# A change to a kernel

A Trainium2 kernel in Tile for eight cores. Each change is traced through the code before it is run; then its result is given, and at the end why.

## The inputs

From the reference program:

~~~python
kernel_name = 'mk_conv_preact_d2_conv_nchw64_r2_238195'
~~~

The reference program's inputs, by name, type and shape, before any split over the cores:

~~~text
x: bfloat16 [4, 32, 128, 128]
L0_conv_W_in: bfloat16 [255, 32]
L0_conv_W_dw: bfloat16 [85, 1, 3, 3]
L0_conv_fft_weight: bfloat16 [85, 1, 1, 8, 5]
L0_conv_W_out: bfloat16 [32, 85]
L1_conv_W_in: bfloat16 [255, 32]
L1_conv_W_dw: bfloat16 [85, 1, 3, 3]
L1_conv_fft_weight: bfloat16 [85, 1, 1, 8, 5]
L1_conv_W_out: bfloat16 [32, 85]
~~~

## The kernel

This version passes the check below. Lines that stand in the diff are not repeated here, as marked.

~~~python
import numpy as np
import ml_dtypes
import concourse.bass as bass
import concourse.tile as tile
from contextlib import ExitStack
from concourse import mybir
from concourse.libnrt import get_dma_mask_from_physical, logical_to_physical_core_id, PhysicalAddress
BF = mybir.dt.bfloat16
F32 = mybir.dt.float32
U32 = mybir.dt.uint32
# ... lines 11 to 23 stand in the diff
    for v in range(5):
        for u in range(8):
            if v in (0, 4):
                if u > 4:
                    continue
                ids = [(u, v)] if u in (0, 4) else [(u, v), (8 - u, v)]
            else:
                ids = [(u, v)]
            ph = 2 * np.pi * (u * hh + v * ww) / 8
            c, s = np.cos(ph), np.sin(ph)
            for b in ((c,) if (v in (0, 4) and u in (0, 4)) else (c, s)):
                rows.append((b / np.linalg.norm(b)).reshape(64))
                widx.append(ids)
    F = np.array(rows)
    assert F.shape == (64, 64) and np.allclose(F @ F.T, np.eye(64))
    S = np.zeros((40, 64))
    for f, ids in enumerate(widx):
        for (u, v) in ids:
            S[u * 5 + v, f] += 1.0 / len(ids)
    return F, S
def _consts():
    F, S = _dft()
    A = np.zeros((8, 2, 8, 2, 64))
    for p in range(2):
        A[:, p, :, p, :] = F.reshape(64, 8, 8).transpose(1, 2, 0)
    A = A.reshape(128, 128)
    cb = np.zeros((128, 512))
    cb[:, 0:128] = np.eye(128)
    cb[:, 128:256] = A
    cb[:, 256:384] = A.T
# ... lines 54 to 67 stand in the diff
    pa = PhysicalAddress.from_phys(phys, node_id=arm.node_id_4)
    return dict(pid=pa.pnc, routing_id=pa.rid, dma_engine_mask=get_dma_mask_from_physical(arm.pa.phys, phys))
def _engines(mask):
# ... lines 71 to 368 stand in the diff
~~~

## The check

Each version is built for the chip and then run in the instruction-level simulator with its race detector on. The run must end, and the outputs must be finite and agree with the reference within bounds. A version can fail by a data race, a semaphore race, a deadlock, NaN or inf, wrong values, a read of memory that it has not written, or a refusal by the build. The simulator fills memory that was never written with NaN and refuses most reads of bytes that still belong to an earlier tile. Tile gives a tile its slot at its first write; tiles of one tag take their slots in the order in which the code first writes them, while other ready work may be reordered; a deadlock over slots is found when the kernel is built. The race detector takes semaphore waits and drains, with what follows from them, as order. Queue order serves between TensorE's matmuls and transposes, except in the row-tile case below; on another engine it does not order a compute instruction's write after an earlier compute instruction's read, whatever the distance. It also counts as data races, when nothing orders them, two engines on one PSUM bank and 32-partition quadrant, reads included; two matmuls from different row tiles of one tiling mode into one bank and quadrant; and two Pool instructions in which different Q7 cores both read or both write the same 16 partitions, the cores being counted from each operand's start partition. A wait on an engine's compute instruction covers its earlier compute instructions. Most reads of SBUF or PSUM bytes last written under another tensor's name are refused, padding included.

## Change 1, to the kernel above

~~~diff
--- before.py
+++ after.py
@@ -11,13 +11,9 @@
 AF = mybir.ActivationFunctionType
 ALU = mybir.AluOpType
 HID, DIM = 85, 32
-BASE = 4
-L = BASE + 66 * 128 + 4
 GN_EPS = 1e-5
-SHIFT = (-1, 0, 1)
-ORDER = (3, 0, 1, 2)
 def input_shard_spec():
-    return {"x": (("core_a", "core_b"), None, None, None)}
+    return {"x": (("core_a", "core_b"), None, "hbm", None)}
 def _dft():
     rows, widx = [], []
     hh, ww = np.meshgrid(np.arange(8), np.arange(8), indexing="ij")
@@ -54,14 +50,8 @@
     cb[0:40, 384:448] = S
     cb[0:40, 448:512] = S
     k = np.arange(128)
-    cf = np.zeros((128, 132), np.float32)
-    cf[:, 0:128] = k[:, None] % 32 == k[None, :] % 32
-    cf[:, 128:132] = k[:, None] // 32 == np.arange(4)[None, :]
-    msk = np.zeros((8, 128, 2), np.float32)
-    for r in range(8):
-        msk[r, :, 0] = r % 2
-        msk[r, :, 1] = 1 - r % 2
-    return cb.astype(ml_dtypes.bfloat16), cf, msk
+    cf = (k[:, None] % 32 == k[None, :] % 32).astype(np.float32) / 16384.0
+    return cb.astype(ml_dtypes.bfloat16), cf
 def _peer(arm, r):
     me = arm.logical
     phys = logical_to_physical_core_id(me - me % 8 + r, arm.node_id_4)
@@ -71,298 +61,321 @@
     return bin(mask).count("1")
 def kernel(tc, ins, outs):
     nc = tc.nc
-    cb_np, cf_np, msk_np = _consts()
+    cb_np, cf_np = _consts()
     cb_d = nc.inline_tensor(cb_np, name="cb")
     cf_d = nc.inline_tensor(cf_np, name="cf")
-    msk_d = nc.inline_tensor(msk_np, name="msk")
     x, out = ins["x"], outs[0]
-    pid = nc.sync.partition_id()
-    h = pid % 2
-    POOL = [mybir.EngineType.Pool]
+    ET = mybir.EngineType
     GROUPS = [list(range(8))]
     with ExitStack() as es:
         pool = es.enter_context(tc.sbuf_pool(name="c", bufs=1))
-        work = es.enter_context(tc.sbuf_pool(name="w", bufs=2))
-        psG = es.enter_context(tc.psum_pool(name="pg", bufs=1))
-        psV = es.enter_context(tc.psum_pool(name="pv", bufs=3))
-        psE = es.enter_context(tc.psum_pool(name="pe", bufs=1))
+        work = es.enter_context(tc.sbuf_pool(name="w", bufs=4))
+        psA = es.enter_context(tc.psum_pool(name="pa", bufs=4))
+        psB = es.enter_context(tc.psum_pool(name="pb", bufs=4))
         dram = es.enter_context(tc.tile_pool(name="d", bufs=1, space=bass.MemoryType.DRAM))
-        XC = [pool.tile([128, L], BF, name=f"XC{l}") for l in range(2)]
-        HX = [pool.tile([128, 2, 136], BF, name=f"HX{l}") for l in range(2)]
-        XS = [pool.tile([128, 4, 512], BF, name=f"XS{l}") for l in range(2)]
-        XH = [pool.tile([128, 4, 4, 128], BF, name=f"XH{l}") for l in range(2)]
-        XB0 = pool.tile([128, 4, 512], BF, name="XB0")
-        XB1 = pool.tile([128, 4, 512], BF, name="XB1")
-        xo = pool.tile([128, 2048], BF, name="xo")
+        es.enter_context(tc.manual_schedule(engines={ET.PE, ET.Activation, ET.DVE}))
+        XB0 = pool.tile([128, 2, 1024], BF, name="XB0")
+        XP = [pool.tile([128, 18, 130], BF, name=f"XP{l}") for l in range(2)]
+        XS = [pool.tile([128, 2, 2, 512], BF, name=f"XS{l}") for l in range(2)]
+        XH = [pool.tile([128, 2, 2, 4, 128], BF, name=f"XH{l}") for l in range(2)]
+        HX = [pool.tile([128, 128], BF, name=f"HX{l}") for l in range(2)]
+        st = [pool.tile([128, 2, n], F32, name=f"st{n}") for n in (2, 4)]
+        sx = [pool.tile([128, 2, n], F32, name=f"sx{n}") for n in (2, 4)]
         X2 = pool.tile([128, 4, 512], BF, name="X2")
-        obuf = dram.tile([4, DIM, 128, 128], BF, name="obuf")
+        obuf = [dram.tile([4, DIM, 2, 4, 512], BF, name=f"obuf{q}") for q in range(4)]
         cb = pool.tile([128, 512], BF, name="cbs")
-        cf = pool.tile([128, 132], F32, name="cfs")
+        comb = pool.tile([128, 128], F32, name="cfs")
         msk = pool.tile([128, 2], F32, name="msks")
-        half = x[0, :, bass.ds(h * 64, 64), :]
-        other = x[0, :, bass.ds((1 - h) * 64, 64), :]
-        for j in range(4):
-            k2, hh = j // 2, j % 2
-            nc.sync.dma_start(out=XB0[32 * j:32 * j + 32, :, :].rearrange("c k (r w) -> c (k r) w", w=64),
-                              in_=half[:, 32 * k2:32 * k2 + 32, 64 * hh:64 * hh + 64])
-        nc.sync.dma_start(out=xo[:], in_=other.rearrange("c (q r) w -> q c (r w)", q=4))
+        mhalf = pool.tile([128, 1], F32, name="mhalf")
+        for kr in range(2):
+            nc.sync.dma_start(out=XB0[:, kr, :], in_=x[0, :, :, :].rearrange("c (j k r) w -> k j c (r w)", j=4, k=2)[kr])
         nc.scalar.dma_start(out=cb[:], in_=cb_d[:])
-        nc.scalar.dma_start(out=cf[:], in_=cf_d[:])
-        nc.sync.dma_start(out=msk[:], in_=msk_d[bass.ds(pid, 1), :, :].rearrange("o p f -> (o p) f"))
+        def load(l, q):
+            W_in, W_dw, W_ff, W_out = (ins[f"L{l}_conv_{n}"] for n in ("W_in", "W_dw", "fft_weight", "W_out"))
+            win = pool.tile([HID, 3, DIM], BF, name=f"win{l}")
+            q.dma_start(out=win[:], in_=W_in[:, :].rearrange("(t o) c -> o t c", t=3))
+            wdw = pool.tile([HID, 9], BF, name=f"wdw{l}")
+            q.dma_start(out=wdw[:], in_=W_dw[:, :, :, :].rearrange("o u a b -> o (u a b)"))
+            wff = pool.tile([HID, 40], BF, name=f"wff{l}")
+            q.dma_start(out=wff[:], in_=W_ff[:, :, :, :, :].rearrange("o u t a b -> o (u t a b)"))
+            wou = pool.tile([DIM, HID], BF, name=f"wou{l}")
+            q.dma_start(out=wou[:], in_=W_out[:, :])
+            return win, wdw, wff, wou
+        raw0 = load(0, nc.scalar)
+        nc.sync.dma_start(out=comb[:], in_=cf_d[:])
+        rows_j = x[0, :, :, :].rearrange("c (j r) w -> r j c w", j=4)
+        nc.sync.dma_start(out=XP[0][32:128, 0, 1:129], in_=rows_j[15, 0:3])
+        nc.sync.dma_start(out=XP[0][0:96, 17, 1:129], in_=rows_j[0, 1:4])
+        raw1 = load(1, nc.sync)
         for l in range(2):
             nc.gpsimd.memset(HX[l][:].bitcast(U32), 0)
-            nc.gpsimd.memset(XC[l][96:128, :].bitcast(U32), 0)
-        for g in range(3):
-            d = BASE - SHIFT[g]
-            nc.sync.dma_start(out=XC[0][32 * g:32 * g + 32, d + 128:d + 65 * 128], in_=half.rearrange("c r w -> c (r w)"))
-        for g in range(3):
-            d = BASE - SHIFT[g]
-            nc.sync.dma_start(out=HX[0][32 * g:32 * g + 32, :, d:d + 128], in_=x[0, :, 63:65, :])
+        nc.gpsimd.memset(mhalf[:], -0.5)
         I, A, AT, E = cb[:, 0:128], cb[:, 128:256], cb[:, 256:384], cb[0:40, 384:512]
-        comb, bdm = cf[:, 0:128], cf[:, 128:132]
-        def weights(l):
-            W_in, W_dw, W_ff, W_out = (ins[f"L{l}_conv_{n}"] for n in ("W_in", "W_dw", "fft_weight", "W_out"))
-            win = pool.tile([HID, 3, DIM], BF, name=f"win{l}")
-            nc.scalar.dma_start(out=win[:], in_=W_in[:, :].rearrange("(t o) c -> o t c", t=3))
-            wdw = pool.tile([HID, 9], BF, name=f"wdw{l}")
-            nc.scalar.dma_start(out=wdw[:], in_=W_dw[:, :, :, :].rearrange("o u a b -> o (u a b)"))
-            wff = pool.tile([HID, 40], BF, name=f"wff{l}")
-            nc.scalar.dma_start(out=wff[:], in_=W_ff[:, :, :, :, :].rearrange("o u t a b -> o (u t a b)"))
-            wou = pool.tile([DIM, HID], BF, name=f"wou{l}")
-            nc.scalar.dma_start(out=wou[:], in_=W_out[:, :])
-            stg = pool.tile([HID, 5, 128], BF, name=f"stg{l}")
-            nc.gpsimd.memset(stg[:, 0:3, 96:128], 0.0)
-            for dy in range(3):
-                nc.vector.tensor_tensor(
-                    out=stg[:, dy, 0:96].rearrange("o (d c) -> o d c", d=3),
-                    in0=win[:, 0, :].unsqueeze(1).broadcast_to([HID, 3, DIM]),
-                    in1=wdw[:, 3 * dy:3 * dy + 3].unsqueeze(2).broadcast_to([HID, 3, DIM]), op=ALU.mult)
+        def bank(p=None):
+            return psB.tile([128, 512], F32, name="b")
+        def expand(l, raw):
+            win, wdw, _, _ = raw
+            rep = pool.tile([HID, 3, 4, DIM], BF, name=f"rep{l}")
+            nc.gpsimd.tensor_copy(out=rep[:], in_=win[:].unsqueeze(2).broadcast_to([HID, 3, 4, DIM]))
+            dia = pool.tile([HID, 9, HID], BF, name=f"dia{l}")
+            nc.gpsimd.tensor_tensor(out=dia[:], in0=I[0:HID, 0:HID].unsqueeze(1).broadcast_to([HID, 9, HID]),
+                                    in1=wdw[:].unsqueeze(2).broadcast_to([HID, 9, HID]), op=ALU.mult)
+            return rep, dia
+        def weights(l, raw, exp):
+            _, _, wff, wou = raw
+            rep, dia = exp
+            lt = [rep[:, t].rearrange("o g c -> o (g c)") for t in range(3)]
+            r = {}
+            pt = bank()
             for t in range(2):
-                nc.vector.tensor_copy(out=stg[:, 3 + t, :].rearrange("o (g c) -> o g c", g=4),
-                                      in_=win[:, 1 + t, :].unsqueeze(1).broadcast_to([HID, 4, DIM]))
-            r = {}
-            r["wc"] = pool.tile([128, 3, HID], F32, name=f"wc{l}")
-            pt = psV.tile([128, 512], F32, name="cv")
-            for dy in range(3):
-                nc.tensor.matmul(pt[:, HID * dy:HID * dy + HID], stg[:, dy, :], I[0:HID, 0:HID], start=True, stop=True)
-            nc.scalar.activation(out=r["wc"][:], in_=pt[:, 0:3 * HID].rearrange("p (d o) -> p d o", d=3), func=AF.Copy)
-            pt = psV.tile([128, 512], F32, name="cv")
-            for t in range(2):
-                nc.tensor.matmul(pt[:, HID * t:HID * t + HID], stg[:, 3 + t, :], I[0:HID, 0:HID], start=True, stop=True)
+                nc.tensor.matmul(pt[:, HID * t:HID * t + HID], lt[1 + t], I[0:HID, 0:HID], start=True, stop=True)
             nc.tensor.matmul(pt[0:HID, 200:200 + DIM], wou[:], I[0:DIM, 0:DIM], start=True, stop=True)
             nc.tensor.matmul(pt[0:40, 240:240 + HID], wff[:], I[0:HID, 0:HID], start=True, stop=True)
-            r["wf"] = pool.tile([128, 4, HID], F32, name=f"wf{l}")
-            nc.vector.tensor_tensor(out=r["wf"][:], in0=pt[:, 0:HID].unsqueeze(1).broadcast_to([128, 4, HID]),
-                                    in1=bdm.unsqueeze(2).broadcast_to([128, 4, HID]), op=ALU.mult)
-            r["wg"] = pool.tile([128, HID], F32, name=f"wg{l}")
-            nc.scalar.activation(out=r["wg"][:], in_=pt[:, HID:2 * HID], func=AF.Copy)
+            r["wfg"] = pool.tile([128, 2, HID], F32, name=f"wfg{l}")
+            nc.scalar.activation(out=r["wfg"][:], in_=pt[:, 0:2 * HID].rearrange("p (t o) -> p t o", t=2), func=AF.Copy)
+            wft = pool.tile([40, HID], BF, name=f"wft{l}")
+            nc.vector.tensor_copy(out=wft[:], in_=pt[0:40, 240:240 + HID])
             r["wo"] = pool.tile([HID, DIM], BF, name=f"wo{l}")
             nc.vector.tensor_copy(out=r["wo"][:], in_=pt[0:HID, 200:200 + DIM])
-            wft = pool.tile([40, HID], BF, name=f"wft{l}")
-            nc.vector.tensor_copy(out=wft[:], in_=pt[0:40, 240:240 + HID])
-            pt = psV.tile([128, 512], F32, name="cv")
+            r["wc"] = pool.tile([128, 9, HID], F32, name=f"wc{l}")
+            for t0, n in ((0, 6), (6, 3)):
+                pt = bank()
+                nc.tensor.matmul(pt[:, 0:n * HID], lt[0], dia[:, t0:t0 + n].rearrange("o t k -> o (t k)"), start=True, stop=True)
+                nc.scalar.activation(out=r["wc"][:, t0:t0 + n], in_=pt[:, 0:n * HID].rearrange("p (t o) -> p t o", o=HID), func=AF.Copy)
+            pt = bank()
             nc.tensor.matmul(pt[:, 0:HID], E, wft[:], start=True, stop=True)
             r["wr"] = pool.tile([128, HID], F32, name=f"wr{l}")
-            nc.scalar.activation(out=r["wr"][:], in_=pt[:, 0:HID], func=AF.Copy)
+            nc.vector.tensor_copy(out=r["wr"][:], in_=pt[:, 0:HID])
             r["dc"] = pool.tile([HID, 1], F32, name=f"dc{l}")
             nc.vector.tensor_copy(out=r["dc"][:], in_=wff[:, 0:1])
             return r
-        mhalf = pool.tile([128, 1], F32, name="mhalf")
-        nc.gpsimd.memset(mhalf[:], -0.5)
-        def mean_ex2(st, name):
-            mv = pool.tile([128, 2], F32, name="mv" + name)
-            nc.vector.bn_aggr(out=mv[:], in_=st[:].rearrange("p k s -> p (k s)"))
-            sums = pool.tile([128, 2], F32, name="sm" + name)
-            nc.vector.tensor_copy(out=sums[:, 0:1], in_=mv[:, 0:1])
-            nc.vector.scalar_tensor_tensor(out=sums[:, 1:2], in0=mv[:, 0:1], scalar=mv[:, 0:1], in1=mv[:, 1:2], op0=ALU.mult, op1=ALU.add)
-            return sums
-        def affine(l, w, sums, inv_n):
-            ps = psE.tile([128, 512], F32, name="e1")
-            for i, s_ in enumerate(sums):
-                nc.tensor.matmul(ps[:, 0:2], comb, s_[:], start=(i == 0), stop=(i == len(sums) - 1))
+        def exchange(l, edges):
+            n = 2 + 2 * l
+            with tc.collective(replica_groups=GROUPS, shared_outs=[sx[l][:], HX[l][:]], sems=2, stream=f"pair{l}") as cc:
+                for arm in tc.SwitchCoreId([ET.Pool]):
+                    rank = arm.logical % 8
+                    t = _peer(arm, rank ^ 1)
+                    e = _engines(t["dma_engine_mask"])
+                    if l == 0:
+                        nc.gpsimd.memset(msk[:, 0:1], float(rank % 2))
+                        nc.gpsimd.memset(msk[:, 1:2], float(1 - rank % 2))
+                    for src, dst in edges(rank % 2):
+                        cc.remote_dma(dst, src, remote_sem=cc.sems[0], **t)
+                    cc.remote_dma(sx[l][:], st[l][:], remote_sem=cc.sems[1], **t)
+                    cc.wait_inc(cc.sems[1], e, acquire=[sx[l][:]])
+                    cc.wait_inc(cc.sems[0], len(edges(rank % 2)) * e, acquire=[HX[l][:]])
+        def affine(l, w):
+            n = 2 + 2 * l
+            ps = bank()
+            nc.tensor.matmul(ps[:, 0:2 * n], comb[:], st[l][:].rearrange("p a n -> p (a n)"), start=True, stop=False)
+            nc.tensor.matmul(ps[:, 0:2 * n], comb[:], sx[l][:].rearrange("p a n -> p (a n)"), start=False, stop=True)
             m = pool.tile([128, 2], F32, name=f"mm{l}")
-            nc.vector.tensor_scalar(out=m[:], in0=ps[:, 0:2], scalar1=inv_n, scalar2=None, op0=ALU.mult)
+            nc.vector.tensor_reduce(out=m[:], in_=ps[:, 0:2 * n].rearrange("p (a n) -> p a n", a=2), axis=mybir.AxisListType.X, op=ALU.add)
             v = pool.tile([128, 2], F32, name=f"vv{l}")
-            nc.vector.scalar_tensor_tensor(out=v[:, 0:1], in0=m[:, 0:1], scalar=m[:, 0:1], in1=m[:, 1:2], op0=ALU.mult, op1=ALU.subtract)
-            nc.vector.tensor_scalar(out=v[:, 1:2], in0=v[:, 0:1], scalar1=-1.0, scalar2=0.0, op0=ALU.mult, op1=ALU.max)
-            nc.vector.tensor_scalar(out=v[:, 1:2], in0=v[:, 1:2], scalar1=GN_EPS, scalar2=None, op0=ALU.add)
+            nc.vector.scalar_tensor_tensor(out=v[:, 0:1], in0=m[:, 0:1], scalar=m[:, 0:1], in1=m[:, 1:2], op0=ALU.mult, op1=ALU.subtract, reverse1=True)
+            nc.vector.tensor_scalar(out=v[:, 1:2], in0=v[:, 0:1], scalar1=0.0, scalar2=GN_EPS, op0=ALU.max, op1=ALU.add)
             s = pool.tile([128, 1], F32, name=f"sc{l}")
             nc.gpsimd.tensor_tensor(out=s[:], in0=v[:, 1:2], in1=mhalf[:], op=ALU.pow)
-            wf = pool.tile([128, 4, HID], BF, name=f"wfe{l}")
-            nc.vector.tensor_scalar(out=wf[:], in0=w["wf"][:], scalar1=s[:], scalar2=None, op0=ALU.mult)
+            mhl = pool.tile([128, 2], BF, name=f"mhl{l}")
+            nc.vector.tensor_scalar(out=mhl[:, 0:1], in0=m[:, 0:1], scalar1=-1.0, scalar2=None, op0=ALU.mult)
+            nc.vector.scalar_tensor_tensor(out=mhl[:, 1:2], in0=m[:, 0:1], scalar=-1.0, in1=mhl[:, 0:1], op0=ALU.mult, op1=ALU.subtract)
             wg = pool.tile([128, HID], BF, name=f"wge{l}")
-            nc.scalar.activation(out=wg[:], in_=w["wg"][:], func=AF.Copy, scale=s[:])
-            wc = pool.tile([128, 3, HID], BF, name=f"wce{l}")
-            nc.scalar.activation(out=wc[:], in_=w["wc"][:], func=AF.Copy, scale=s[:])
-            mm = pool.tile([128, 2], F32, name=f"mp{l}")
-            nc.vector.tensor_tensor(out=mm[:], in0=m[:, 0:1].broadcast_to([128, 2]), in1=msk[:], op=ALU.mult)
-            for i, slot in ((0, 0), (1, 65)):
-                nc.vector.tensor_scalar(out=XC[l][0:96, BASE + 128 * slot:BASE + 128 * slot + 128], in0=HX[l][0:96, i, BASE:BASE + 128],
-                                        scalar1=msk[0:96, i:i + 1], scalar2=mm[0:96, 1 - i:2 - i], op0=ALU.mult, op1=ALU.add)
-            xv = XC[l][:, BASE:BASE + 66 * 128].rearrange("p (r w) -> p r w", w=128)
-            for p0, c0 in ((0, 0), (64, 127)):
-                nc.vector.tensor_copy(out=xv[p0:p0 + 32, :, c0:c0 + 1], in_=m[p0:p0 + 32, 0:1].unsqueeze(1).broadcast_to([32, 66, 1]))
-            mhl = pool.tile([128, 2], BF, name=f"mhl{l}")
-            nc.vector.tensor_copy(out=mhl[:, 0:1], in_=m[:, 0:1])
-            nc.vector.tensor_tensor(out=mhl[:, 1:2], in0=m[:, 0:1], in1=mhl[:, 0:1], op=ALU.subtract)
-            pb = psE.tile([128, 512], F32, name="e1")
-            nc.tensor.matmul(pb[0:HID, 0:2], wg[0:32, :], mhl[0:32, :], start=True, stop=True)
-            nc.tensor.matmul(pb[0:HID, 2:4], wf[0:32, 0, :], mhl[0:32, :], start=True, stop=True)
-            for dy in range(3):
-                nc.tensor.matmul(pb[0:HID, 4:6], wc[:, dy, :], mhl[:], start=(dy == 0), stop=(dy == 2))
-            bb = pool.tile([HID, 6], F32, name=f"bb{l}")
-            nc.vector.tensor_scalar(out=bb[:], in0=pb[0:HID, 0:6], scalar1=-1.0, scalar2=None, op0=ALU.mult)
-            b3 = pool.tile([HID, 3], F32, name=f"b3{l}")
-            nc.vector.tensor_tensor(out=b3[:], in0=bb[:].rearrange("p (a b) -> p a b", b=2)[:, :, 0],
-                                    in1=bb[:].rearrange("p (a b) -> p a b", b=2)[:, :, 1], op=ALU.add)
-            bc = pool.tile([HID, 1], F32, name=f"bc{l}")
-            nc.vector.scalar_tensor_tensor(out=bc[:], in0=b3[:, 1:2], scalar=w["dc"][:], in1=b3[:, 2:3], op0=ALU.mult, op1=ALU.add)
-            return dict(w, wfe=wf, wge=wg, wce=wc, bg=b3[:, 0:1], bc=bc)
-        def transform(l, kk):
-            p0 = psV.tile([128, 512], F32, name="cv")
+            nc.scalar.activation(out=wg[:], in_=w["wfg"][:, 1], func=AF.Copy, scale=s[:])
+            wf = pool.tile([128, HID], BF, name=f"wfe{l}")
+            nc.vector.tensor_scalar(out=wf[:], in0=w["wfg"][:, 0], scalar1=s[:], scalar2=None, op0=ALU.mult)
+            wc = pool.tile([128, 9, HID], BF, name=f"wce{l}")
+            nc.scalar.activation(out=wc[:, 0:4], in_=w["wc"][:, 0:4], func=AF.Copy, scale=s[:])
+            nc.vector.tensor_scalar(out=wc[:, 4:9], in0=w["wc"][:, 4:9], scalar1=s[:], scalar2=None, op0=ALU.mult)
+            mp = pool.tile([128, 2], F32, name=f"mp{l}")
+            nc.gpsimd.tensor_tensor(out=mp[:], in0=m[:, 0:1].broadcast_to([128, 2]), in1=msk[:], op=ALU.mult)
+            for i, p0, row in ((0, 0, 0), (1, 96, 17)):
+                nc.gpsimd.tensor_scalar(out=XP[l][p0:p0 + 32, row, 1:129], in0=HX[l][p0:p0 + 32, :],
+                                        scalar1=msk[p0:p0 + 32, i:i + 1], scalar2=mp[p0:p0 + 32, 1 - i:2 - i], op0=ALU.mult, op1=ALU.add)
+            nc.gpsimd.tensor_copy(out=XP[l][:, :, 0:130:129], in_=m[:, 0:1].unsqueeze(1).broadcast_to([128, 18, 2]))
+            return dict(w, wfe=wf, wge=wg, wce=wc, mhl=mhl, m=m)
+        def gate_bias(l, w):
+            pb = psA.tile([128, 512], F32, name="cv")
+            for i in range(2):
+                nc.tensor.matmul(pb[0:HID, 0:1], w["wge"][0:32, :], w["mhl"][0:32, i:i + 1], start=(i == 0), stop=(i == 1), tile_position=(0, 0))
+            w["bg"] = pool.tile([HID, 1], F32, name=f"bg{l}")
+            nc.vector.tensor_copy(out=w["bg"][:], in_=pb[0:HID, 0:1])
+        def conv_bias(l, w):
+            pb = psA.tile([128, 512], F32, name="cv")
+            for i in range(2):
+                nc.tensor.matmul(pb[0:HID, 0:1], w["wfe"][0:32, :], w["mhl"][0:32, i:i + 1], start=(i == 0), stop=(i == 1), tile_position=(0, 0))
+            for t in range(9):
+                for i in range(2):
+                    nc.tensor.matmul(pb[0:HID, 1:2], w["wce"][0:32, t, :], w["mhl"][0:32, i:i + 1],
+                                     start=(t == 0 and i == 0), stop=(t == 8 and i == 1), tile_position=(0, 0))
+            w["bc"] = pool.tile([HID, 1], F32, name=f"bc{l}")
+            pc = pool.tile([HID, 2], F32, name=f"pc{l}")
+            nc.vector.tensor_copy(out=pc[:], in_=pb[0:HID, 0:2])
+            nc.vector.scalar_tensor_tensor(out=w["bc"][:], in0=pc[:, 0:1], scalar=w["dc"][:], in1=pc[:, 1:2], op0=ALU.mult, op1=ALU.add)
+        def transform(l, kr, hh):
+            p0 = bank()
             for s in range(4):
-                nc.tensor.matmul(p0[:, 128 * s:128 * s + 128], XS[l][:, kk, 128 * s:128 * s + 128], I, start=True, stop=True)
+                nc.tensor.matmul(p0[:, 128 * s:128 * s + 128], XS[l][:, kr, hh, 128 * s:128 * s + 128], I, start=True, stop=True)
             xt = work.tile([128, 4, 128], BF, name="xt")
             nc.scalar.activation(out=xt[:].rearrange("p s n -> p (s n)"), in_=p0[:], func=AF.Copy)
-            p1 = psV.tile([128, 512], F32, name="cv")
+            p1 = bank()
             for s in range(4):
                 nc.tensor.matmul(p1[:, 128 * s:128 * s + 128], xt[:, s, :], A, start=True, stop=True)
-            nc.scalar.activation(out=XH[l][:, kk].rearrange("p s n -> p (s n)"), in_=p1[:], func=AF.Copy)
-        def mix(l, w, kk):
+            nc.scalar.activation(out=XH[l][:, kr, hh].rearrange("p s n -> p (s n)"), in_=p1[:], func=AF.Copy)
+        def mix(l, w, kr, hh):
+            pts = [bank() for _ in range(4)]
+            for s in range(4):
+                for j in range(4):
+                    nc.tensor.matmul(pts[j][:, HID * s:HID * s + HID], XH[l][32 * j:32 * j + 32, kr, hh, s, :], w["wfe"][32 * j:32 * j + 32, :],
+                                     start=True, stop=True, tile_position=(32 * j, 0))
             v2 = work.tile([128, 4, 4, HID], BF, name="v2")
-            for s in range(4):
-                pt = psE.tile([128, 512], F32, name="e1")
-                nc.tensor.matmul(pt[:, 0:4 * HID], XH[l][:, kk, s, :], w["wfe"][:].rearrange("p j o -> p (j o)"), start=True, stop=True)
-                nc.vector.tensor_tensor(out=v2[:, s], in0=pt[:, 0:4 * HID].rearrange("p (j o) -> p j o", j=4),
+            for j in range(4):
+                nc.vector.tensor_tensor(out=v2[:, j], in0=pts[j][:, 0:4 * HID].rearrange("p (s o) -> p s o", s=4),
                                         in1=w["wr"][:].unsqueeze(1).broadcast_to([128, 4, HID]), op=ALU.mult)
             return v2
-        def gate(l, w, kk):
-            gt = psG.tile([128, 4, 512], F32, name="gt")
-            for j in range(4):
-                nc.tensor.matmul(gt[0:HID, j, :], w["wge"][32 * j:32 * j + 32, :], XS[l][32 * j:32 * j + 32, kk, :],
-                                 start=True, stop=True, tile_position=(32 * j, 0))
-            ge = work.tile([HID, 4, 512], BF, name="ge")
-            for i in range(2):
-                nc.scalar.activation(out=ge[:, 2 * i:2 * i + 2, :], in_=gt[0:HID, 2 * i:2 * i + 2, :], func=AF.Gelu, bias=w["bg"])
-            return ge
-        def conv(l, w, kk, v2, ge):
-            xv = XC[l][:, BASE:BASE + 66 * 128].rearrange("p (r s w) -> p s r w", s=8, w=16)
+        def gate(l, w, g, ge, pair):
+            a, b = g
+            pts = {j: bank() for j in pair}
+            for j in pair:
+                P = slice(32 * j, 32 * j + 32)
+                rhs = XS[0][P, a, b, :] if l == 0 else XP[1][P, 1 + 8 * a + 4 * b:5 + 8 * a + 4 * b, 1:129]
+                o = pts[j][0:HID, :] if l == 0 else pts[j][0:HID, :].rearrange("p (r w) -> p r w", w=128)
+                nc.tensor.matmul(o, w["wge"][P, :], rhs, start=True, stop=True, tile_position=(32 * j, 0))
+            for j in pair:
+                nc.scalar.activation(out=ge[:, j, :], in_=pts[j][0:HID, :], func=AF.Gelu, bias=w["bg"][:])
+        def conv(l, w, g, cvs, taps):
+            a, b = g
+            for t in taps:
+                dy, dx = t // 3, t % 3
+                for j in range(4):
+                    P = slice(32 * j, 32 * j + 32)
+                    if l == 0:
+                        rhs = XP[0][P, 8 * a + dy:8 * a + dy + 8, 64 * b + dx:64 * b + dx + 64].rearrange("p r (s w) -> p s r w", w=16)
+                        o = cvs[j][0:HID, :].rearrange("p (s r w) -> p s r w", s=4, w=16)
+                    else:
+                        rhs = XP[1][P, 8 * a + 4 * b + dy:8 * a + 4 * b + dy + 4, dx:dx + 128]
+                        o = cvs[j][0:HID, :].rearrange("p (r w) -> p r w", w=128)
+                    nc.tensor.matmul(o, w["wce"][P, t, :], rhs, start=(t == 0), stop=False, tile_position=(32 * j, 0))
+        def inverse(l, w, g, cvs, v2s, ge):
+            a, b = g
             fu = work.tile([HID, 4, 512], BF, name="fu")
             for j in range(4):
-                k, hh = 4 * (j // 2) + kk, j % 2
-                cv = psV.tile([128, 512], F32, name="cv")
-                cvv = cv[0:HID, :].rearrange("p (s r w) -> p s r w", s=4, w=16)
-                for dy in range(3):
-                    nc.tensor.matmul(cvv, w["wce"][:, dy, :], xv[:, 4 * hh:4 * hh + 4, 8 * k + dy:8 * k + dy + 8, :],
-                                     start=(dy == 0), stop=False)
-                for s in range(4):
-                    nc.tensor.matmul(cv[0:HID, 128 * s:128 * s + 128], v2[:, s, j, :], AT, start=False, stop=(s == 3))
-                nc.vector.scalar_tensor_tensor(out=fu[:, j, :], in0=cv[0:HID, :], scalar=w["bc"][:], in1=ge[:, j, :], op0=ALU.add, op1=ALU.mult)
+                if l == 0:
+                    for s in range(4):
+                        nc.tensor.matmul(cvs[j][0:HID, 128 * s:128 * s + 128], v2s[0][:, j, s, :], AT, start=False, stop=(s == 3))
+                else:
+                    o = cvs[j][0:HID, :].rearrange("p (r s w) -> p s r w", s=8, w=16)
+                    for s in range(8):
+                        nc.tensor.matmul(o[:, s], v2s[s // 4][:, j, s % 4, :], AT[:, 64 * b:64 * b + 64], start=False, stop=(s == 7))
+                if j % 2 == 0:
+                    nc.vector.scalar_tensor_tensor(out=fu[:, j, :], in0=cvs[j][0:HID, :], scalar=w["bc"][:], in1=ge[:, j, :], op0=ALU.add, op1=ALU.mult)
+                else:
+                    tm = work.tile([HID, 512], BF, name="tm")
+                    nc.scalar.activation(out=tm[:], in_=cvs[j][0:HID, :], func=AF.Identity, bias=w["bc"][:])
+                    nc.vector.tensor_tensor(out=fu[:, j, :], in0=tm[:], in1=ge[:, j, :], op=ALU.mult)
             return fu
-        st1 = pool.tile([128, 4, 6], F32, name="st1")
-        def finish0(w, kk, fu):
-            po = psV.tile([128, 512], F32, name="cv")
+        def wout(l, w, q, g, fu):
+            a, b = g
+            po = bank()
             for j in range(4):
                 nc.tensor.matmul(po[32 * j:32 * j + 32, :], w["wo"][:], fu[:, j, :], start=True, stop=True, tile_position=(0, 32 * j))
-            nc.vector.tensor_tensor(out=XS[1][:, kk, :], in0=po[:], in1=XS[0][:, kk, :], op=ALU.add)
-            nc.gpsimd.tensor_copy(out=XB1[:, kk, :].rearrange("p (r s w) -> p s r w", s=4, w=16),
-                                  in_=XS[1][:, kk, :].rearrange("p (s r w) -> p s r w", s=4, w=16))
-            nc.vector.bn_stats(out=st1[:, kk, :], in_=XS[1][:, kk, :])
-            for j in range(4):
-                k2, hh = j // 2, j % 2
-                for g in range(3):
-                    d = BASE - SHIFT[g]
-                    row = 1 + 32 * k2 + 8 * kk
-                    dst = XC[1][32 * g:32 * g + 32, d:d + 66 * 128].rearrange("p (r w) -> p r w", w=128) if d + 66 * 128 <= L else None
-                    nc.sync.dma_start(out=dst[:, row:row + 8, 64 * hh:64 * hh + 64],
-                                      in_=XB1[32 * j:32 * j + 32, kk, :].rearrange("p (r w) -> p r w", w=64))
-        def finish1(w, kk, fu):
-            po = psV.tile([128, 512], F32, name="cv")
-            for j in range(4):
-                k2, rh = j // 2, j % 2
-                nc.tensor.matmul(po[32 * j:32 * j + 32, :].rearrange("p (r s w) -> p r s w", r=4, s=8), w["wo"][:],
-                                 fu[:, 2 * k2:2 * k2 + 2, :].rearrange("p h (s r w) -> p r (h s) w", s=4, w=16)[:, 4 * rh:4 * rh + 4],
-                                 start=True, stop=False, tile_position=(0, 32 * j))
-                for hh in range(2):
-                    jj = 2 * k2 + hh
-                    nc.tensor.matmul(po[32 * j:32 * j + 32, :].rearrange("p (r h s w) -> p r h s w", r=4, h=2, s=4)[:, :, hh],
-                                     I[:, 32 * jj:32 * jj + 32],
-                                     XS[1][:, kk, :].rearrange("p (s r w) -> p r s w", s=4, w=16)[:, 4 * rh:4 * rh + 4],
-                                     start=False, stop=(hh == 1), tile_position=(0, 32 * j))
-            nc.scalar.activation(out=X2[:, kk, :], in_=po[:], func=AF.Copy)
-        w0 = weights(0)
-        st0 = pool.tile([128, 8, 6], F32, name="st0")
-        for kk in range(4):
-            nc.vector.bn_stats(out=st0[:, kk, :], in_=XB0[:, kk, :])
-        for kk in ORDER:
-            nc.gpsimd.tensor_copy(out=XS[0][:, kk, :].rearrange("p (s r w) -> p s r w", s=4, w=16),
-                                  in_=XB0[:, kk, :].rearrange("p (r s w) -> p s r w", s=4, w=16))
-        for kk in range(4):
-            nc.vector.bn_stats(out=st0[:, 4 + kk, :], in_=xo[:, 512 * kk:512 * kk + 512])
-        for kk in ORDER:
-            transform(0, kk)
-        w0 = affine(0, w0, [mean_ex2(st0, "0")], 0.25)
-        def layer(l, w, finish):
+            if l == 0:
+                nc.vector.scalar_tensor_tensor(out=XS[1][:, a, b, :], in0=po[:], scalar=1.0, in1=XS[0][:, a, b, :], op0=ALU.mult, op1=ALU.add,
+                                               accum_out=st[1][:, 0, q:q + 1])
+                jk = work.tile([128, 512], BF, name="jk")
+                nc.scalar.activation(out=jk[:], in_=XS[1][:, a, b, :], func=AF.Square, accum_out=st[1][:, 1, q:q + 1])
+                strips = XS[1][:, a, b, :].rearrange("p (s r w) -> p r s w", s=4, w=16)
+                nc.gpsimd.tensor_copy(out=XP[1][:, 1 + 8 * a:9 + 8 * a, 1 + 64 * b:65 + 64 * b].rearrange("p r (s w) -> p r s w", w=16), in_=strips)
+                if a == 0:
+                    nc.sync.dma_start(out=XP[1][0:96, 17, 1 + 64 * b:65 + 64 * b], in_=strips[32:128, 0])
+                else:
+                    nc.sync.dma_start(out=XP[1][32:128, 0, 1 + 64 * b:65 + 64 * b], in_=strips[0:96, 7])
+            else:
+                nc.vector.tensor_tensor(out=X2[:, q, :].rearrange("p (r w) -> p r w", w=128), in0=po[:].rearrange("p (r w) -> p r w", w=128),
+                                        in1=XP[1][:, 1 + 8 * a + 4 * b:5 + 8 * a + 4 * b, 1:129], op=ALU.add)
+                nc.sync.dma_start(out=out[0, :, 0:64, :].rearrange("c (j q r) w -> q j c (r w)", j=4, q=4)[q], in_=X2[:, q, :])
+        G = ((0, 0), (0, 1), (1, 0), (1, 1))
+        def layer(l, w, fill, tail):
+            new = lambda n: work.tile([HID, 4, 512], BF, name=n)
+            ge = new("ge")
+            gate(l, w, G[0], ge, (0, 1))
+            gate_bias_done = None
+            v2 = {}
+            v2[0] = mix(l, w, *G[0])
+            gate(l, w, G[0], ge, (2, 3))
+            if l == 1:
+                v2[1] = mix(l, w, *G[1])
+            conv_bias(l, w)
             prev = None
-            for kk in ORDER:
-                ge = gate(l, w, kk)
-                v2 = mix(l, w, kk)
-                fu = conv(l, w, kk, v2, ge)
-                finish(w, kk, fu)
-                if l == 0:
-                    if prev is not None:
-                        transform(1, prev)
-                    prev = kk
-            if l == 0:
-                transform(1, prev)
-        layer(0, w0, finish0)
-        w1 = weights(1)
-        sums1 = mean_ex2(st1, "1")
-        sxr = pool.tile([128, 2], F32, name="sxr")
-        hx = HX[1]
-        with tc.collective(replica_groups=GROUPS, shared_outs=[sxr[:], hx[:]], sems=2, stream="pair") as cc:
-            for arm in tc.SwitchCoreId(POOL):
-                rank = arm.logical % 8
-                t = _peer(arm, rank ^ 1)
-                n = _engines(t["dma_engine_mask"])
-                kk, k2, r, slot = (3, 1, 7, 0) if rank % 2 == 0 else (0, 0, 0, 1)
-                for hh in range(2):
-                    j = 2 * k2 + hh
-                    for g in range(3):
-                        d = BASE - SHIFT[g] + 64 * hh
-                        cc.remote_dma(hx[32 * g:32 * g + 32, slot, d:d + 64], XB1[32 * j:32 * j + 32, kk, 64 * r:64 * r + 64],
-                                      remote_sem=cc.sems[0], **t)
-                cc.remote_dma(sxr[:], sums1[:], remote_sem=cc.sems[1], **t)
-                cc.wait_inc(cc.sems[0], 6 * n, acquire=[hx[:]])
-                cc.wait_inc(cc.sems[1], n, acquire=[sxr[:]])
-        w1 = affine(1, w1, [sums1, sxr], 0.125)
-        layer(1, w1, finish1)
-        def rows(b, hf, kk):
-            v = obuf[b].rearrange("c (f k g t r) w -> f g k t c (r w)", f=2, k=2, g=4, t=2)
-            return v[hf, kk]
-        with tc.collective(replica_groups=GROUPS, shared_outs=[obuf[:]], sems=4, stream="gather") as cc:
-            for arm in tc.SwitchCoreId(POOL):
+            for q, g in enumerate(G):
+                nxt = q + 1 < 4
+                k = q + 1 + l
+                if k < 4:
+                    v2[k] = mix(l, w, *G[k])
+                cvs = [psA.tile([128, 512], F32, name="cv") for _ in range(4)]
+                conv(l, w, g, cvs, range(0, 4))
+                if nxt:
+                    gn = new("ge")
+                    gate(l, w, G[q + 1], gn, (0, 1))
+                conv(l, w, g, cvs, range(4, 7))
+                if nxt:
+                    gate(l, w, G[q + 1], gn, (2, 3))
+                conv(l, w, g, cvs, range(7, 9))
+                fu = inverse(l, w, g, cvs, [v2[q]] if l == 0 else [v2[2 * g[0]], v2[2 * g[0] + 1]], ge)
+                if prev is not None:
+                    wout(l, w, q - 1, G[q - 1], prev)
+                for f in fill[q]:
+                    f()
+                prev = fu
+                if nxt:
+                    ge = gn
+            wout(l, w, 3, G[3], prev)
+            for f in tail:
+                f()
+        exp0 = expand(0, raw0)
+        for kr in range(2):
+            jk = work.tile([128, 1024], BF, name="jq")
+            nc.scalar.activation(out=jk[:], in_=XB0[:, kr, :], func=AF.Square, accum_out=st[0][:, 1, kr:kr + 1])
+            nc.vector.tensor_copy(out=XS[0][:, kr].rearrange("p h (s r w) -> p r (h s) w", s=4, w=16),
+                                  in_=XB0[:, kr, :].rearrange("p (r s w) -> p r s w", s=8, w=16))
+            jk = work.tile([128, 1024], BF, name="jr")
+            nc.vector.tensor_scalar(out=jk[:], in0=XB0[:, kr, :], scalar1=1.0, scalar2=0.0, op0=ALU.mult, op1=ALU.add, accum_out=st[0][:, 0, kr:kr + 1])
+            nc.gpsimd.tensor_copy(out=XP[0][:, 1 + 8 * kr:9 + 8 * kr, 1:129], in_=XB0[:, kr, :].rearrange("p (r w) -> p r w", w=128))
+        exchange(0, lambda odd: [(XB0[0:32, 0, 0:128], HX[0][96:128, :])] if odd else [(XB0[96:128, 1, 896:1024], HX[0][0:32, :])])
+        w0 = weights(0, raw0, exp0)
+        transform(0, 0, 0)
+        transform(0, 0, 1)
+        w0 = affine(0, w0)
+        exp1 = expand(1, raw1)
+        gate_bias(0, w0)
+        box = {}
+        def prep1():
+            box["w"] = weights(1, raw1, exp1)
+        T = lambda l, g: (lambda: transform(l, *g))
+        layer(0, w0, [[T(0, G[2])], [T(0, G[3])], [prep1, T(1, G[0])], [T(1, G[1])]], [])
+        def edges1(odd):
+            return [(XP[1][0:32, 1, 1:129], HX[1][96:128, :])] if odd else [(XP[1][96:128, 16, 1:129], HX[1][0:32, :])]
+        exchange(1, edges1)
+        transform(1, *G[2])
+        w1 = affine(1, box["w"])
+        gate_bias(1, w1)
+        transform(1, *G[3])
+        layer(1, w1, [[]] * 4, [])
+        with tc.collective(replica_groups=GROUPS, shared_outs=[o[:] for o in obuf], sems=4, stream="gather") as cc:
+            for arm in tc.SwitchCoreId([ET.Pool]):
                 rank = arm.logical % 8
                 if rank:
                     t = _peer(arm, 0)
-                    for q, kk in enumerate(ORDER):
-                        cc.remote_dma(rows(rank // 2, rank % 2, kk), X2[:, kk, :], remote_sem=cc.sems[q], **t)
+                    for q in range(4):
+                        cc.remote_dma(obuf[q][rank // 2, :, rank % 2].rearrange("c j n -> j c n"), X2[:, q, :], remote_sem=cc.sems[q], **t)
                 else:
-                    cc.wait_entry_barrier(synchronizes=[obuf[:]])
+                    cc.wait_entry_barrier(synchronizes=[o[:] for o in obuf])
                     tot = 0
                     for r in range(1, 8):
                         src = logical_to_physical_core_id(arm.logical + r, arm.node_id_4)
                         tot += _engines(get_dma_mask_from_physical(src, arm.pa.phys))
-                    for q, kk in enumerate(ORDER):
-                        for k2 in range(2):
-                            for rh in range(2):
-                                j = 2 * k2 + rh
-                                r0 = 32 * k2 + 8 * kk + 4 * rh
-                                nc.gpsimd.dma_start(out=out[0, :, r0:r0 + 4, :].rearrange("c r w -> c (r w)"), in_=X2[32 * j:32 * j + 32, kk, :])
-                    for q, kk in enumerate(ORDER):
-                        cc.wait_inc(cc.sems[q], tot, acquire=[obuf[:]])
-                        src = obuf[:].rearrange("b c (f g r) w -> (b c) f g (r w)", f=4, g=4)[:, :, kk, :]
-                        dst = out[:, :, :, :].rearrange("b c (f g r) w -> (b c) f g (r w)", f=4, g=4)[:, :, kk, :]
-                        nc.gpsimd.dma_start(out=dst[:, 2:4], in_=src[:, 2:4]) if False else None
-                        nc.gpsimd.dma_start(out=dst[0:32, 2:4], in_=src[0:32, 2:4])
+                    for q in range(4):
+                        cc.wait_inc(cc.sems[q], tot, acquire=[obuf[q][:]])
+                        dst = out[:, :, :, :].rearrange("b c (f j q r) w -> q (b c) (f j) (r w)", f=2, j=4, q=4)[q]
+                        src = obuf[q][:].rearrange("b c f j n -> (b c) (f j) n")
                         nc.gpsimd.dma_start(out=dst[32:128], in_=src[32:128])
+                        nc.gpsimd.dma_start(out=dst[0:32, 4:8], in_=src[0:32, 4:8])
~~~

### Trace

1. Hunks in order.
 - Constants and sharding: `BASE`, `L`, `SHIFT`, `ORDER` go. `x` is also split over `"hbm"` on dim 2, so each core holds [1,32,64,128].
 - `_consts`: `cf` becomes a [128,128] channel comb divided by 16384. `msk` is no longer inline.
 - Pools: `work` bufs=4, PSUM `psA` tag "cv" ×4 and `psB` tag "b" ×4, PE/ACT/DVE manually scheduled.
 - Buffers: `XP` [128,18,130] replaces `XC`; `HX` is [128,128]; `st`/`sx` hold sums; four `obuf[q]`.
 - Functions: expand, weights, exchange (now per layer), affine, biases, transform, mix, gate, conv, inverse, wout, layer.
 - Gather: each core stores its own half by sync DMA; rank 0 copies the rest.

2. Input geometry. `"c (j k r) w -> k j c (r w)"` with j=4, k=2 gives r=8, so `XB0[:, kr, :]` receives 4·32 rows of 1024. Partition 32j+c holds rows 16j+8kr onward. `rows_j[15,0:3]` fills `XP[0][32:128, 0]`, the row above blocks 1 to 3. `rows_j[0,1:4]` fills `XP[0][0:96, 17]`. Left over are partitions 0:32 of row 0, 96:128 of row 17, and columns 0 and 129. The `affine` lines write exactly these. No unwritten byte reaches conv.

3. Halo direction. The even core sends `XB0[96:128, 1, 896:1024]`, its row 63, to the peer's `HX[0][0:32]`. The odd core sends row 0 to `HX[0][96:128]`. With `msk[:,0]`=odd and `msk[:,1]`=even, i=0 computes HX·odd + m·even and i=1 computes HX·even + m·odd. The image borders get the mean, the inner edges the neighbour's row. `memset(HX[l]...)` keeps the unsent side finite. Signs agree.

4. Does Pool run different Q7 cores over the same 16 partitions? The i=1 `tensor_scalar` starts at partition 96, so core 0 reads `msk[96:112]`, which core 6 read in the `mp` multiply. The second instruction also reads `mp`, so Tile must make it wait for the multiply. The following column copy writes columns 0 and 129, the row write covers 1:129, and it reads `m`, which i=1 does not; the bytes differ, but partitions 96:112 are the same, on core 6 in the copy and core 0 in i=1. The kernel that passes also had a memset of `XC[l][96:128, :]` beside full-height ones on other bytes, and such a pair was not refused there. Suspicion closes.

5. Semaphores. Each exchange waits for `e` on `sems[1]` and for 1·e on `sems[0]`, since `edges` lists one transfer. Only one peer increments either, with separate sems for the two payloads. Streams `pair0` and `pair1` differ. `sx` is fully written by the remote copy of [128,2,n]. The sources `XB0`, `st`, `XP[1]` columns 1:129 are not overwritten afterwards. The counts are met.

6. Statistics. `st[0]` gets sum and square sum per kr, n=2; `st[1]` per q, n=4. The two fp32 matmuls add own and peer sums through the 1/16384 comb: 128·128 positions per channel, the right divisor. `reverse1=True` with subtract gives m1 − m0². `mhl` holds −m as high part and residue. Bias then is −W·m, and conv_bias sums nine taps with mean padding, plus `dc` times the wf part. Consistent.

7. Weights. `dia` is a diagonal per tap; `rep` transposed against it gives [128, n·85] with n=6: 510 ≤ 512 columns. Ranges 0:170, 200:232, 240:325 are disjoint single-shot groups; a later start clears bits, not data, as the Trainium skill's PSUM page says. Closes.

8. PSUM slots. 4+4 banks fill all eight. `mix` takes four "b" banks and its own DVE products free them. `gate` takes two, freed by its Gelu. `wout` and `transform` take one at a time. `cvs` takes four "cv", all read inside `inverse` of the same q; the bias tiles are read at once by DVE. Every release of a slot stands before the fifth tile's first write in traced order, so in-order PE, ACT and DVE do not wait on a later instruction. No cycle shows.

9. Row tiles. `conv` writes `cvs[j]` only from row tile 32j; `mix` and `gate` likewise one row tile per bank. When a slot passes from j=0 to another j, an ACT or DVE read stands between, with its waits. `inverse` then accumulates into `cvs[j]` with K=128, the full-height mode. Is that a conflict? The check names different row tiles of one tiling mode; a 32-row tile and the full array are two modes, and otherwise matmul order serves. The Trainium skill's TensorE page states that matmuls complete in program order. This is the place with most doubt, but no stated rule is broken.

10. Accumulation flags. conv t=0 has start, later taps none; each `cvs[j]` is its own bank, and inverse slices are columns already set, so they add. `conv_bias` opens column 1 after column 0 finished. Fine.

11. Layer schedule, l=0: mixes 0 and 1 use transforms made before; `T(0,G[2])` runs in fill[0], mix 2 at q=1; `T(0,G[3])` in fill[1], mix 3 at q=2. `T(1,G[0])` in fill[2] follows wout(0) at q=1; `T(1,G[1])` in fill[3] follows wout(1) at q=2. For l=1, `v2[0]`, `v2[1]` exist before q=0, `v2[2]` at q=0, `v2[3]` at q=1, used at q=2. Four live `v2` fit bufs=4.

12. Layer-1 order. `inverse` takes `AT[:, 64*b:64*b+64]`, four of eight rows by 16, into `o[:, s]` of [85,4,16]: 64 elements each. Conv rows 8a+4b+dy match. `XP[1]` rows 0/17 come from strips 7/0 through DMA for both b. `X2[:, q]` is then rows 4q of each block.

13. Output. Local store: q-major view, rows 0:64 of batch 0. Rank 0 adds `dst[32:128]` and `dst[0:32, 4:8]` (rank 1's half), so no overlap with its sync store. `obuf[q]` b=0,f=0 is never read. Other ranks write their own `out`, which the old root-only store shows is not consulted.

14. Operand legality. DVE operands take at most one PSUM input; Pool touches only SBUF; partition starts are 0, 32, 96. `accum_out` targets are fp32. The builder's treatment of `reverse1` and `accum_out` is not printed, but the forms are ordinary.

15. Weighing: no fault followed through. The riskiest new access is the full-height accumulation onto row-tiled banks in `inverse`, closed by `cvs[j]` receiving only tile 32j in conv and by matmul order. The forecast is a pass, with residual risk in the rewrite's size.

Verdict before the run: it passes the check (chance of passing: 73 in 100).

### Result

The version passed the check.

## Why change 1 passed

A near version deadlocked:

~~~text
concourse.bass_interp.DeadlockException: Deadlock detected!
Tile v2_6221 (needed by I-6222, InstTensorTensor from kernel.py::232) is waiting for a slot of tag 'v2' (without tag= or offset=, a tile's tag is its name) of pool 'w' (bufs=3); all of that tag's slots are held by v2_6021, v2_6052, v2_6102.
Tile b_6247 (needed by I-6249, InstMatmult from kernel.py::242) is waiting for a slot of tag 'b' (without tag= or offset=, a tile's tag is its name) of pool 'pb' (bufs=4); all of that tag's slots are held by b_6201, b_6202, b_6203, b_6204.
If the tiles on a line above must be live at the same time, raise bufs= for their tag or give some of them another tag.
[cut]
~~~

From that version to this one:

~~~diff
--- before.py
+++ after.py
@@ -70,5 +70,5 @@
     with ExitStack() as es:
         pool = es.enter_context(tc.sbuf_pool(name="c", bufs=1))
-        work = es.enter_context(tc.sbuf_pool(name="w", bufs=3))
+        work = es.enter_context(tc.sbuf_pool(name="w", bufs=4))
         psA = es.enter_context(tc.psum_pool(name="pa", bufs=4))
         psB = es.enter_context(tc.psum_pool(name="pb", bufs=4))
@@ -369,4 +369,5 @@
                         cc.remote_dma(obuf[q][rank // 2, :, rank % 2].rearrange("c j n -> j c n"), X2[:, q, :], remote_sem=cc.sems[q], **t)
                 else:
+                    cc.wait_entry_barrier(synchronizes=[o[:] for o in obuf])
                     tot = 0
                     for r in range(1, 8):
~~~

The tightest place is tag `v2` in layer 1. `inverse` reads `v2s[s // 4]` from `[v2[2 * g[0]], v2[2 * g[0] + 1]]`, so `v2[0]` and `v2[1]` are needed at q=0 and again at q=1. `k = q + 1 + l` traces mix 2 at q=0 and mix 3 at q=1, and mix 3 stands before that second `inverse`. Four `v2` tiles are therefore live when mix 3 makes its first write. `work` with `bufs=4` gives exactly four slots. The other added line, `cc.wait_entry_barrier(synchronizes=[o[:] for o in obuf])`, takes no slot of `v2` or `b`, so it has no part in the deadlock reported; whether the version would pass without it is not shown.

With `bufs=3` the message shows `v2_6221` waiting on `v2_6021`, `v2_6052` and `v2_6102`, likely layer 1's `v2[3]` waiting on `v2[0]` to `v2[2]`. The product that would write it is also the reader that frees the four `b` banks, likely `b_6201` to `b_6204`. The next matmul needing a bank, likely `gate` for `b_6247`, cannot start. Under `manual_schedule` PE reaches the `inverse` matmuls that would release `v2[0]` only after that matmul, which closes the cycle.

The deciding rule, that a tile waits at its first write for a slot of its tag, comes from the task's statement and the message. Layer 0 uses only `v2[q]` in `inverse`, so two tiles are live there.

On a chip. No chip run of this version is shown, and a pass in the simulator leaves that open.

The trace in hindsight. Step 11 decided it: "Four live v2 fit bufs=4" is the count that the near version breaks.

Step 14 is false in "partition starts are 0, 32, 96": `32 * j` with j=2 gives 64 as well, in `mix`, `gate`, `conv` and `wout`.

Step 15 put the greatest risk on the accumulation in `inverse`, while the near run failed on slots. Step 8 counted only the PSUM slots, although a `b` bank that `mix` takes is freed only once the product has its `v2` slot.

Step 4 closed the shared Pool partitions partly by analogy with the earlier kernel, and step 14 left the handling of `reverse1` and `accum_out` open. The pass settles these, and the doubt in step 9, for the simulator only.

To carry over. When a loop under a manual schedule produces tiles ahead of their use, count the tiles of one tag still to be read at each first write, including those a later trip reads again, and compare with `bufs`. Then follow which other tag's slots the blocked writer would have freed.
